# A change to a kernel

A Trainium2 kernel in raw Bass. Each change is traced through the code before it is run; then its result is given, and at the end why.

## The inputs

From the reference program:

~~~python
kernel_name = 'mk_seq_postln_d1_jaxref_r4_3b8f8a'
~~~

The reference program's inputs, by name, type and shape:

~~~text
L0_attn_hidden_states: float32 [8, 512, 512]
L0_attn_in_proj_w: float32 [2048, 512]
L0_attn_conv_w: float32 [1024, 4]
L0_attn_conv_b: float32 [1024]
L0_attn_x_proj_w: float32 [64, 1024]
L0_attn_dt_proj_w: float32 [1024, 32]
L0_attn_dt_proj_b: float32 [1024]
L0_attn_A_log: float32 [1024, 16]
L0_attn_D: float32 [1024]
L0_attn_out_proj_w: float32 [512, 1024]
L0_ffn_gate_w: float32 [8, 512]
L0_ffn_expert_w: float32 [8, 512, 512]
L0_ffn_expert_b: float32 [8, 512]
~~~

## The kernel

This version passes the check below. Parts that the changes do not touch are left out, as marked.

~~~python
from contextlib import ExitStack
import concourse.bass as bass
from concourse import mybir
ALU = mybir.AluOpType
ACT = mybir.ActivationFunctionType
F32 = mybir.dt.float32
U32 = mybir.dt.uint32
I32 = mybir.dt.int32
AX = mybir.AxisListType
P = 128
NB = 8
L = 512
DM = 512
DI = 2 * DM
NS = 16
RANK = DM // 16
TAPS = 4
NE = 8
TOP = 2
KD = DM // P
ND = DI // P
NT = L // P
KX = RANK + 2 * NS
HALF = DI // DM
EPS = 1e-5
TILES = (TOP * L + NE * (P - 1)) // P
BANKS = 2
SLOTS = 17
USES_BANK = ("z", "zb", "moeL", "den", "denF", "out", "outF", "gate", "gateF", "wTF", "count", "wT", "bias", "moe", "x", "xproj", "Ct", "dt")
TURNED = ("yT", "x1T", "xsT", "xsL", "yinit", "yTF", "x1TF")
FIRST_HALF = {"gyF": "gy", "yTF": "yT", "outF": "out", "lnF": "ln1", "x1TF": "x1T", "logF": "logits", "gateF": "gate", "routeF": "route", "wTF": "wT"}
OF_HALF = {v: k for k, v in FIRST_HALF.items()}
STEPS = NS * ND
NH = NT
PAIR = NT // 2
HL = L // 2
FIRST_EXPERTS = 6
KEPT_SLOTS = [15, 16, 0, 1, 14, 15, 16, 0]
GONE = range(NE - 5)
KEPT = range(NE - 5, NE)
LAST_DEN = [(t, e) for t in range(PAIR) for e in range(FIRST_EXPERTS, NE)] + [(t, e) for t in range(PAIR, NT) for e in [*KEPT, *GONE]]
ENGINES = ("sp", "pe", "act", "pool", "dve")
# ... lines 43 to 49 left out
    + per_tile("ln1") + each("x1T", NT) + [("gate",), ("count",), ("place",), ("route",)] + each("scale", TOP * NT) + each("scatter", TOP * NT)
# ... lines 51 to 56 left out
Z = [x for i in range(HALF * NT) for x in (("z", i), ("z2", i))]
ZB = [x for i in range(HALF * NT) for x in (("zb", i), ("zb2", i))]
# ... lines 59 to 68 left out
def tasks(x, alone):
    name, k = x[0], x[-1] if len(x) > 1 else 0
    t = k // HALF if name in ("yT", "gy", "sz") else None
    mm, turn = 0.88, 0.6
    ev = "dve" if alone else "act"
    def silu(name, before_pe, before_act):
        if x[0] != name:
            return []
        own = [(x, "pe", 0.1), ((name + "2", k - 1), "act", 0), ((name, k - 2), "pool", 0.1), ((name, k - 2), "sp", 4)]
        return [("pe", mm, before_pe + [((name + "2", k - 2), "act", 0), ((name, k - 3), "pool", 0)]), ("act", 1.25, own + before_act),
                ("pool", 1.3, [((name + "2", k), "act", 0.1)]), ("sp", 0.5, [(x, "pool", 0.1)])]
    return {
        "fin": [("sp", 0.5, [(("gate", 1), "dve", 8)] if alone else [(("row", 4), "dve", 0)] + [(("moeL", k), "sp", 4) for k in (TILES - 2, TILES - 1)] if k < 2 else [(("store", k - 2), "sp", 3.5)])],
        "next_z": [("sp", 0.5, [(("yT", HALF * NT - 1), "pe", 0.1), (("row", 60 + 12 * k), "dve", 0)])],
        "next_res": [("sp", 0.5, [(("bias", k), "sp", 2.5)])],
        "gather0": [("pool", 1.6, [(("fin", k), "sp", 4)])],
        "gather1": [("pool", 1.6, [(("gather0", k), "pool", 4.5)])],
        "est": [("dve", 1.1, [(("gather1", k), "pool", 4.5)])],
        "ln2": [("act", 1.7, [(("est", k), "dve", 0.1)])],
        "store": [("sp", 0.5, [(("ln2", k), "act", 0.1)])],
        "load_Wo": [("sp", 1.0, [(("sz", 1), "sp", 0)] * (not alone))],
        "load_res": [("sp", 0.5, [(("sz", 1), "sp", 0)] * (not alone))],
        "sz": [("sp", 0.5, [(("gy", k - 2), "pool", 0.1)])],
        "gy": [] if alone else [("pool", 1.4, [(("sz", k), "sp", 5), (("szE", k // HALF), "sp", 8), (("row", 2 * (t + 1) if t is not None else 0), "dve", 0.1)])],
        "yT": [("pe", turn, [(("gy", k), "pool", 0.1), (("out", k // 2 - 2), "pe", 0)] + [(("den", k // 2 - 2), "pe", 0)] * alone), ("act", 0.6, [(x, "pe", 0.1)])],
        "out": [("pe", mm, [(("yT", 2 * k + 1), "act", 0.1), (("load_Wo",), "sp", 11)]), ("dve", 1.8, [(x, "pe", 0.1), (("load_res", k), "sp", 6)])],
        "ln1": [("act", 1.7, [(("out", k), "dve", 0.1)])],
        "x1T": [("pe", turn, [(("ln1", k), "act", 0.1), (("out", k // 2 + 2), "pe", 0)][:1 if alone else 2] if name == "x1T" else []), ("act", 0.6, [(x, "pe", 0.1)])],
        "logits": [("pe", 1.2, [(("x1T", k), "act", 0.1)])],
        "gate": [("pe", 3.0, [(("x1T", t), "act", 0.1) for t in range(NT)])] * (not alone)
                + [("dve", 2.6 - 0.8 * alone, [(x, "pe", 0.1), (("logits", PAIR * k + 1), "pe", 0.1)]), ("act", 0.3, [(x, "dve", 0.1)])],
        "count": [("pe", 2.2, [(("gate",), "dve", 0.1)])],
        "place": [("dve", 1.8, [(("count",), "pe", 0.1)])],
        "route": [("dve", 1.2, [(("place",), "dve", 0), (("gate", k) if alone else ("gate",), "act", 0.1)])],
        "scale": [("act", 0.75, [(("route",), "dve", 0.1), (("store", NT - 1), "sp", 4) if alone else (("z", HALF * NT - 1), "sp", 4)])],
        "scatter": [("pool", 1.1, [(("scale", k), "act", 0.1), (("place",), "dve", 0.1)])],
        "load_E": [("sp", 2.5, [(("place",), "dve", 0.1), (("x", KD - 1), "pe", 0.1), (("x", ND - 1), "pe", 0.1), (("moeL", TILES - 1), "pe", 0.1)])],
        "load_D": [("sp", 0.5, [])],
        "den": den_tasks(x, mm),
# ... lines 108 to 166 left out
def plan(pieces, steps, pace):
    todo, done, rows = {e: [] for e in ENGINES}, {}, {e: [] for e in ENGINES}
    for x in pieces:
        for e, cost, after in tasks(x, not steps):
# ... lines 171 to 176 left out
    halved = steps > STEPS
# ... lines 178 to 234 left out
    while any(todo.values()) or current:
        for e in ENGINES:
            if free[e] > now + 1e-6:
                continue
            ready = steps and main_ready(e)
            if e == "dve" and ready and tokens > 0:
                ready = not any(all(ended(*p) for p in after) for _, _, after in todo["dve"])
            if e == "pe" and ready and not current:
                ready = not any(x[0] in TURNED and following[e, x[0]] == x[1] and may_start(x) and all(ended(*p) for p in after) for x, _, after in todo["pe"])
# ... lines 244 to 289 left out
        self.halved = steps > STEPS
# ... lines 291 to 296 left out
        self.half = {x: sum(self.turned_at[y] == self.turned_at[x] for y in turns[:k]) for x, k in self.turned.items()}
# ... lines 298 to 303 left out
        self.after = {x: (self.blocks[s] + next_blocks[s:s + 1])[k + 1:k + 2] for x, (s, k) in self.place.items()}
        self.rows = {engine: [[(x, share) if engine == "pe" else x for row, x, share in order[engine] if row == k] for k in range(steps or 1)] for engine in ENGINES}
W_Z = [[("Wz", 0)], [("Wz", 1)]]
# ... lines 307 to 309 left out
W_X, W_O = [[("Wx", 0)], [("Wx", 1)]], [[("Wo", 0)], [("Wo", 1)]]
# ... lines 311 to 332 left out
def by_urgency(bonus):
# ... lines 334 to 336 left out
        for e, cost, after in tasks(x, False):
# ... lines 338 to 341 left out
    for key, (_, after) in work.items():
# ... lines 343 to 346 left out
    def tail(key):
# ... lines 348 to 353 left out
SEG_PRO = Segment(by_urgency({"ZB": -95, "Z": 7, "lb": -12, "lW": 135, "px": 47, "ps": -104, "pp": 76, "sk": -47, "py": 6, "pd": 21}), 0.36, W_Z + W_X, W_Z)
# ... lines 355 to 358 left out
LAST_ROWS = [x for t in range(PAIR, NT) for x in [("yT", HALF * t + h) for h in range(HALF)] + [("out", t), ("ln1", t), ("x1T", t), ("logits", t)]]
SEG_LAST = Segment([("load_D", e) for e in GONE] + LAST_ROWS + [("gate", 1), ("route", 1), ("wT", 1)]
# ... lines 361 to 379 left out
class When:
    def __init__(self, seg, b, odd, bank_base, turned_base, w_base, before):
        self.seg, self.b, self.odd, self.turned_base = seg, b, odd, turned_base
        self.d, self.e, self.p = b - 2, b - 1, b + 1
        self.bank_base, self.w_base = bank_base, w_base
        self.tail, self.home, self.before = seg is SEG_LAST, self, before
        self.final = Final(self) if seg is SEG_EPI else None
    def rows(self, engine):
        for step in range(self.seg.steps or 1):
            yield step, self.seg.rows[engine][step]
    def bank(self, piece):
        k = self.seg.use[piece]
        return k % BANKS, self.bank_base + k // BANKS + 1
# ... lines 393 to 404 left out
class Final:
    def __init__(self, home):
        self.seg, self.home, self.tail = home.seg, home, True
        self.b, self.e, self.d, self.odd = NB, NB - 1, NB - 2, NB % 2
    def bank(self, piece):
        return self.home.bank((OF_HALF[piece[0]],) + piece[1:])
# ... lines 411 to 424 left out
def build(nc, hid, hidT, w_inT, conv_w, conv_b, w_xT, w_dtT, dt_b, A_log, D, w_outT, gateT, w_expT, exp_b, ident_c, before_c, ramp_c, out):
    with ExitStack() as ctx:
        def sb(name, shape, dt=F32):
            return ctx.enter_context(nc.sbuf_tensor(name, shape, dt))
        def sem(name):
            return ctx.enter_context(nc.semaphore(name))
        def pair(name):
            return [sem(f"{name}{s}") for s in range(2)]
# ... lines 433 to 436 left out
        before = sb("before", [P, P])
# ... lines 438 to 444 left out
        eps = sb("eps", [P, 1])
        wslot = [sb(f"wslot{s}", [P, KD, DM]) for s in range(2)]
        hT = sb("hidT", [P, KD, L])
        rows = sb("rows", [P, L])
        xdbl, wTs = rows[0:KX, :], rows[KX:P, :]
        side = [sb(f"side{s}", [P, L]) for s in range(2)]
        delta = [sb(f"delta{s}", [P, ND, L]) for s in range(2)]
# ... lines 452 to 459 stand in the diff
        zs = [sb(f"zs{s}", [P, DM]) for s in range(2)]
        spare = [sb(f"spare{s}", [P, DM]) for s in range(2)]
        tokT = sb("tokT", [P, NT, DM])
        res = sb("res", [P, NT, DM])
        st = sb("st", [P, 2, NT, 6])
        mv = sb("mv", [P, 2, NT, 2])
        lnv = sb("lnv", [P, 2, NT])
        rstd = lnv
        less = sb("less", [P, 2, NT])
        shift = sb("shift", [P, 2, NT])
        lg = sb("lg", [P, NT, NE])
        mx = sb("mx", [P, NT, 8])
        mi = sb("mi", [P, NT, 8], U32)
        hit = sb("hit", [P, NT, TOP, NE])
# ... lines 474 to 477 left out
        mix = sb("mix", [P, NT, TOP])
        hit_w = sb("hit_w", [P, NT, TOP, NE])
# ... lines 480 to 491 left out
        def rows_of(w, t):
            return (ysb + spare)[t if w.tail else t % 2][:, :]
# ... lines 494 to 511 left out
        def early_z(t, first, stop):
            if t < PAIR:
                return hT[:, HALF * t + first:HALF * t + stop, :]
            return u[0][:, HALF * t + first:HALF * t + stop, :]
        def part_of(q, halved):
            per = PAIR if halved else NH
            n, c, i = q // per % NS, q // per // NS, q % per
            return n, PAIR * c + i, columns(n, c, halved)[0] + i * P
        def columns(n, c, halved):
            if not halved:
                return 0, L
            first = NS // 2 - n // 2 if c == 0 else 0
# ... lines 524 to 534 stand in the diff
        z_dram = nc.dram_tensor("gate_scratch", (NB, L, DI), F32).ap()
        x1_dram = nc.dram_tensor("x1_scratch", (NB, L, DM), F32).ap()
        xs_dram = nc.dram_tensor("sorted_tokens", (TILES * P, DM), F32).ap()
        ys_dram = nc.dram_tensor("sorted_results", (TILES * P, DM), F32).ap()
        conv_in = sem("conv_in")
        const_in = sem("const_in")
        negA_ready = sem("negA_ready")
# ... lines 542 to 557 left out
        bank_taken = [sem(f"bank_taken{s}") for s in range(BANKS)]
# ... lines 559 to 570 left out
        dbu_done = sem("dbu_done")
        scan_done = sem("scan_done")
        hT_done = sem("hT_done")
        acc_done = sem("acc_done")
        turned_full = sem("turned_full")
        turned_taken = sem("turned_taken")
        z_ready = sem("z_ready")
        zsig_step = sem("zsig_step")
        gy_done = sem("gy_done")
        res_ready = sem("res_ready")
        st_done = pair("st_done")
        mv_ready = pair("mv_ready")
        less_ready = pair("less_ready")
        lnv_ready = pair("lnv_ready")
        rstd_ready = pair("rstd_ready")
        shift_ready = pair("shift_ready")
        x1_ready = sem("x1_ready")
        mix_ready = sem("mix_ready")
        staged = sem("staged")
        route_step = sem("route_step")
        last_step = pair("last_step")
        gap_ready = sem("gap_ready")
# ... lines 593 to 601 left out
        gathered = [sem(f"gathered{t}") for t in range(NT)]
        out_ready = sem("out_ready")
        last_ready = sem("last_ready")
        out_stored = [sem(f"out_stored{t}") for t in range(NT)]
        seen, seen_sp, seen_pool = sem("seen"), sem("seen_sp"), sem("seen_pool")
# ... lines 607 to 620 left out
        def slot_of(w, s):
            if s < 2:
                return wslot[s][:, :, :]
            if s >= SLOTS - 2:
                return hT[:, :, :] if s == SLOTS - 2 else u[1 - w.odd][:, KD:2 * KD, :]
            if s < 4:
                return delta[w.odd if w.tail else 1 - w.odd][:, (s - 2) * KD:(s - 1) * KD, :]
            if s == SLOTS - 3:
                return u[1 - w.odd][:, 0:KD, :] if w.seg is SEG_EPI else res[:, :, :]
# ... lines 630 to 636 stand in the diff
        def tokens_of(w, k, b):
            slot, come, tiles_in = tile_slot(k)
            return zs[slot][:, :], xs_in[slot], b * (16 * tiles_in) + 16 * come
        def results_of(w, k, b):
            slot, come, tiles_in = tile_slot(k)
            return ysb[slot][:, :], ys_stored[slot], b * (16 * tiles_in) + 16 * come
        blk = ctx.enter_context(nc.Block())
        @blk.sync
        def _(sync):
# ... lines 646 to 678 left out
            def piece(w, x):
                name = x[0]
                block, used_up = block_of(x)
                if name == "fin":
                    t = x[1]
                    if t < 2 or w.tail:
                        for k in range(2):
                            slot, _, tiles_in = tile_slot(k)
# ... lines 687 to 881 left out
        def _(pe):
# ... lines 883 to 901 left out
            def turned_piece(w, x):
# ... lines 903 to 916 left out
                elif name == "yT":
                    t, h = x[1] // HALF, x[1] % HALF
                    pe.wait_ge(gy_done, w.e * (HALF * NT) + (x[1] + 1))
                    for k in range(KD):
                        mm = nc.tensor.transpose(ps[:, tok(k)], y[1 - w.odd][:, t, (h * KD + k) * P:(h * KD + k + 1) * P], ident[:, :])
                elif name == "x1T":
                    t = x[1]
                    pe.wait_ge(x1_ready, w.e * NT + (t + 1))
                    for k in range(KD):
                        mm = nc.tensor.transpose(ps[:, tok(k)], res[:, t, tok(k)], ident[:, :])
                elif name in ("xsT", "xsL"):
                    k = x[1]
                    rows, come, count = tokens_of(w, k, w.e if name == "xsT" else w.d)
                    pe.wait_ge(come, count)
                    for i in range(KD):
                        mm = nc.tensor.transpose(ps[:, tok(i)], rows[:, tok(i)], ident[:, :])
                mm.then_inc(turned_full, 1)
            def piece(w, x, share):
# ... lines 935 to 946 left out
                if block:
                    slot_w, loads = w.weights(block)
                    W = slot_of(w if loads is not None else w.before, slot_w)
# ... lines 950 to 953 left out
                if name == "x":
# ... lines 955 to 961 left out
                    mm = accumulate(ps[:, :], lambda k: W[:, k, tok(j % KD)], lambda k: hT[:, k, :], KD, share)
                elif name == "xproj":
# ... lines 964 to 972 left out
                    if w.seg is SEG_FIRST:
                        mm = accumulate(ps[0:KX, :], lambda k: w_x(True)[:, k, :], lambda k: u[1 - w.odd][:, k, :], ND, share)
                    else:
                        mm = accumulate(ps[:, :], w_x_wide, lambda k: u[1 - w.odd][:, k, :], ND, share)
                elif name == "Ct":
# ... lines 978 to 980 left out
                    for t in range(NT):
                        mm = nc.tensor.matmul(ps[:, t * NS:(t + 1) * NS], rows[:, tok(t)], ident[:, RANK + NS:KX], start=True, stop=True)
                elif name == "dt":
# ... lines 984 to 988 left out
                    mm = nc.tensor.matmul(ps[:, :], w_rows[:, j * P:(j + 1) * P], rows[:, :], start=True, stop=True)
                elif name in ("z", "zb"):
# ... lines 991 to 993 left out
                    mm = accumulate(ps[:, :], lambda k: hT[:, k, tok(t)], lambda k: W[:, k, :], KD, share)
                elif name == "out":
# ... lines 996 to 1001 left out
                    mm = accumulate(ps[:, :], lambda k: y_turned(w, HALF * t + k // KD)[:, tok(k % KD)],
                                    lambda k: slot_of(w.home, 2 + k // KD)[:, k % KD, :], ND, share)
                elif name == "gate":
                    pe.wait_ge(turned_taken, w.turn(("x1T", NT - 1))[2])
                    for t in range(NT):
                        mm = accumulate(ps[:, t * NE:(t + 1) * NE], lambda k: x1_turned(w, t)[:, tok(k)], lambda k: gate[:, k, :], KD)
                elif name == "logits":
                    t = x[1]
                    pe.wait_ge(turned_taken, w.turn(("x1T", t))[2])
                    mm = accumulate(ps[:, t * NE:(t + 1) * NE], lambda k: x1_turned(w, t)[:, tok(k)], lambda k: gate[:, k, :], KD)
                elif name == "wT":
                    first, end_t, g = group_of(x)
                    pe.wait_ge(wt_ready, w.e + 1 + g)
                    for t in range(first, end_t):
                        mm = nc.tensor.matmul(ps[0:NE, tok(t)], wt[:, t, :], ident[:, :], start=True, stop=True)
                elif name == "bias":
# ... lines 1018 to 1020 left out
                    mm = nc.tensor.matmul(ps[:, :], wTs[:, tok(t)], expb, start=True, stop=True)
                elif name == "count":
                    pe.wait_ge(hits_ready, w.e + 1)
                    for t in range(NT):
                        mm = nc.tensor.matmul(ps[:, NT * NE:(NT + 1) * NE], ones[:, :], hits[:, t, :], start=(t == 0), stop=(t == NT - 1))
                    for i in range(NT):
                        mm = nc.tensor.matmul(ps[:, i * NE:NT * NE], (ones if i else before)[:, :], hits[:, 0:NT - i, :],
                                              start=(i == 0), stop=(i == NT - 1))
                elif name == "moe":
# ... lines 1030 to 1032 left out
                    mm = accumulate(ps[:, :], lambda i: tokT[:, k % NT, tok(i)], lambda i: W[:, i, :], KD, share)
                elif name in ("den", "denF"):
# ... lines 1035 to 1038 left out
                    mm = accumulate(ps[:, :], lambda i: x1_turned(final, t)[:, tok(i)], lambda i: W[:, i, :], KD, share)
                elif name == "moeL":
# ... lines 1041 to 1043 left out
                    mm = accumulate(ps[:, :], lambda i: side[k % 2][:, tok(i)], lambda i: W[:, i, :], KD, share)
                if share == SHARES.get(name, 1) - 1 and not (name == "logits" and x[1] % PAIR < PAIR - 1):
                    mm.then_inc(bank_full[s], 1)
            def period(w):
                first = w.seg is SEG_PRO
                for step, pieces in w.rows("pe"):
# ... lines 1050 to 1053 left out
                    elif w.seg.steps and step in w.seg.part_at and not first:
                        state_part(w.b - 1, q + NS * NH, False, first, turns)
                    for x, share in pieces:
                        piece(w, x, share)
            def last(w):
                for q in range(NS * NH - PAIR, NS * NH):
                    state_part(NB - 1, q, True, False, w.turned_base)
                period(w)
            periods(pe, period, last)
        @blk.scalar
        def _(act):
            for j in range(KD):
                act.dma_start(delta[0][:, 0:KD, tok(j)], block_src(("Wx", 0))[:, :, tok(j)]).then_inc(head_w[j], 16)
            nc.scalar.preload_act_table_set("natural_log_exp_and_others")
            act.wait_ge(conv_in, 32)
            act.wait_ge(zeros_ready, 2)
            def normalize(mean_ready, count, base, t, rows, ready):
                act.wait_ge(mean_ready, count)
                nc.scalar.activation(lnv[:, base, t:t + 1], mv[:, base, t, 1:2], ACT.Ln, bias=eps[:, 0:1]).then_inc(lnv_ready[base], 1)
                nc.scalar.activation(less[:, base, t:t + 1], mv[:, base, t, 0:1], ACT.Copy, scale=-1.0).then_inc(less_ready[base], 1)
                act.wait_ge(lnv_ready[base], count)
                nc.scalar.activation(rstd[:, base, t:t + 1], lnv[:, base, t:t + 1], ACT.Exp, scale=-0.5).then_inc(rstd_ready[base], 1)
                act.wait_ge(rstd_ready[base], count)
                act.wait_ge(less_ready[base], count)
                nc.scalar.activation(shift[:, base, t:t + 1], less[:, base, t:t + 1], ACT.Copy, scale=rstd[:, base, t:t + 1]).then_inc(shift_ready[base], 1)
                act.wait_ge(shift_ready[base], count)
                nc.scalar.activation(rows, rows, ACT.Identity, bias=shift[:, base, t:t + 1], scale=rstd[:, base, t:t + 1]).then_inc(ready, 1)
            def piece(w, x):
                name = x[0]
                if name in FIRST_HALF:
# ... lines 1084 to 1091 left out
                if name in TURNED:
                    slot, half, count = w.turn(x)
                    ps = turned_slot(w, slot, half)
                    act.wait_ge(turned_full, count)
                if name == "xproj" and w.p > 1:
                    sb, vb = w.bank(("bias", NT - 1))
                    act.wait_ge(bank_full[sb], vb)
                    nc.scalar.activation(wTs[0:NE, :], w_rows[KX:KX + NE, DM:DI], ACT.Copy).then_inc(weights_cleared, 1)
# ... lines 1100 to 1106 left out
                elif name == "sig":
                    j, base = x[1], w.p * (3 * ND) + 3 * x[1]
# ... lines 1109 to 1116 left out
                elif name == "sig2":
                    j, base = x[1], w.p * (3 * ND) + 3 * x[1]
# ... lines 1119 to 1155 left out
                elif name in ("z", "zb"):
# ... lines 1157 to 1165 left out
                    base = b * (3 * HALF * NT) + 3 * i
                    a = side[i % 2][:, :]
                    nc.scalar.activation(a, ps[:, :], ACT.Exp, scale=-1.0).then_inc(zsig_step, 1)
                    nc.scalar.activation(zs[i % 2][:, :], ps[:, :], ACT.Copy).then_inc(bank_taken[s], 1)
                elif name in ("z2", "zb2"):
                    i, base = x[1], (w.p if name == "z2" else w.b) * (3 * HALF * NT) + 3 * x[1]
                    a = side[i % 2][:, :]
                    act.wait_ge(zsig_step, base + 1)
                    nc.scalar.activation(a, a, ACT.Ln, bias=1.0).then_inc(zsig_step, 1)
                    act.wait_ge(zsig_step, base + 2)
                    nc.scalar.activation(a, a, ACT.Exp, scale=-1.0).then_inc(zsig_step, 1)
                elif name == "xsL":
                    nc.scalar.activation(side[x[1] % 2][:, :], ps, ACT.Copy).then_inc(turned_taken, 1)
                elif name == "x1T":
                    nc.scalar.activation(x1_turned(w, x[1]), ps, ACT.Copy).then_inc(turned_taken, 1)
                elif name == "yT":
                    nc.scalar.activation(y_turned(w, x[1]), ps, ACT.Copy).then_inc(turned_taken, 1)
                elif name == "xsT":
                    nc.scalar.activation(tokT[:, x[1] % NT, :], ps, ACT.Copy).then_inc(turned_taken, 1)
                elif name == "ln1":
                    normalize(mv_ready[0], w.e * NT + (x[1] + 1), 0, x[1], res[:, x[1], :], x1_ready)
                elif name == "ln2":
                    normalize(mv_ready[1], w.d * NT + (x[1] + 1), 1, x[1], rows_of(w, x[1]), out_ready)
                elif name == "fln2":
                    normalize(mv_ready[0], w.b * NT + (x[1] + 1), 0, x[1], res[:, x[1], :], last_ready)
                elif name == "scale":
                    i = x[1]
                    if i == 0:
                        act.wait_ge(mix_ready, w.e + 1)
                        act.wait_ge(x1_ready, w.e * NT + NT)
                        act.wait_ge(gy_done, w.e * (HALF * NT) + HALF * NT)
                        for k in range(2):
                            act.wait_ge(z_stored[k], (w.b + 2) * (16 * NT) if w.seg in (SEG_TWO, SEG_FULL) else NB * (16 * NT))
                    nc.scalar.activation(stage[i], res[:, i // TOP, :], ACT.Copy, scale=mix[:, i // TOP, i % TOP:i % TOP + 1]).then_inc(staged, 1)
                elif name == "gate":
                    first, end_t, g = group_of(x)
                    act.wait_ge(gap_ready, w.e + 1 + g)
                    nc.scalar.activation(eg[:, first:end_t], gap[:, first:end_t], ACT.Exp).then_inc(eg_ready, 1)
                elif name in ("moe", "moeL"):
                    rows, stored, count = results_of(w, x[1], w.e if name == "moe" else w.d)
                    if x[1] >= 2:
                        act.wait_ge(stored, count - 16)
# ... lines 1208 to 1210 left out
                    nc.scalar.activation(rows, ps[:, :], ACT.Copy).then_inc(bank_taken[s], 1)
                elif name == "wT":
                    first, end_t, _ = group_of(x)
                    nc.scalar.activation(wTs[0:NE, first * P:end_t * P], ps[0:NE, first * P:end_t * P], ACT.Copy).then_inc(bank_taken[s], 1)
            def load_half_B(w, m):
                cols = slice(m // NS * HL, (m // NS + 1) * HL)
                act.wait_ge(dbu_done, w.b * (NS * ND) + (m - 1) * (ND // 2))
                act.dma_start(Bbc[m % 2][:, cols], b_dram[w.b, m % NS:m % NS + 1, cols].broadcast_to((P, HL))).then_inc(b_loaded[m % 2], 16)
# ... lines 1219 to 1228 stand in the diff
                if w.seg is SEG_PRO:
                    act.wait_ge(negA_ready, 2)
                for step, pieces in w.rows("act"):
                    if w.seg.steps:
                        decay(w, step)
                    if w.seg.halved and step % ND == 0 and step // ND + 1 < w.seg.states:
                        load_half_B(w, step // ND + 1)
                    if step == 1 and w.b > 2 and w.seg.steps:
# ... lines 1237 to 1242 left out
        def _(pool):
            def piece(w, x):
                if x[0] == "gyF":
# ... lines 1246 to 1249 left out
                    nc.gpsimd.tensor_tensor(y_half, y_half, y[1 - w.odd][:, t, part], ALU.mult).then_inc(gy_done, 1)
# ... lines 1251 to 1259 left out
                elif x[0] in ("gather0", "gather1"):
                    t, c = x[1], ("gather0", "gather1").index(x[0])
                    if t == 0 and c == 0:
                        for k in range(2):
                            slot, _, tiles_in = tile_slot(k)
# ... lines 1265 to 1304 left out
            def period(w):
                for step, pieces in w.rows("pool"):
# ... lines 1307 to 1317 left out
                    elif w.seg.halved and j % 2 == 0:
# ... lines 1319 to 1323 left out
                        pool.wait_ge(scan_done, w.b * (NS * ND) + (k // 2 * 6 - 6 if k < 4 else 2 * k - 6))
                        nc.gpsimd.tensor_tensor(half_dbu[k % 4].rearrange("p (k t) -> p k t", k=2), u[w.odd][:, j:j + 2, cols],
                                                Bbc[n % 2][:, cols].unsqueeze(1).broadcast_to((P, 2, HL)), ALU.mult).then_inc(dbu_done, 1)
# ... lines 1327 to 1332 left out
        def _(dve):
            nc.vector.memset(w_rows[:, :], 0.0).then_inc(zeros_ready, 1)
            nc.vector.memset(rows[:, :], 0.0).then_inc(zeros_ready, 1)
            nc.vector.memset(eps[:, :], EPS).then_inc(pads_ready, 1)
            nc.vector.memset(ysb[0][:, :], 0.0).then_inc(pads_ready, 1)
            nc.vector.memset(ones[:, :], 1.0).then_inc(pads_ready, 1)
            dve.wait_ge(pads_ready, 3)
            def state_part(b, q, halved, odd, first):
                n, t, _ = part_of(q, halved)
                y_part = y[odd][:, t, :]
                dve.wait_ge(hT_done, b * (NS * NH) + (q + 1))
                if not (first and n == 0):
                    dve.wait_ge(acc_done, b * (NS * NH) + (q + 1 - (PAIR if halved else NH)))
                nc.vector.scalar_tensor_tensor(y_part, hTp[q % 2][:, :], Ct[odd][:, t, n:n + 1], y_part, ALU.mult, ALU.add).then_inc(acc_done, 1)
            ROUTE_STEPS = 2 * NT + 11
            def statistics(e, base, t, rows):
                nc.vector.bn_stats(st[:, base, t, :], rows).then_inc(st_done[base], 1)
                dve.wait_ge(st_done[base], e * NT + (t + 1))
                dve.sem_inc(seen, 1)
                nc.vector.bn_aggr(mv[:, base, t, :], st[:, base, t, :]).then_inc(mv_ready[base], 1)
            def piece(w, x):
                name = x[0]
                if name in FIRST_HALF:
                    piece(w.final, (FIRST_HALF[name],) + x[1:])
                    return
                if name in ("Ct", "out", "gate", "bias", "den", "denF"):
                    s, v = w.bank(x)
                    ps = bank[s]
                    dve.wait_ge(bank_full[s], v)
                if name == "x":
                    j = x[1]
                    s, v = w.bank(x)
                    dve.wait_ge(tap0_done, w.p * ND + (j + 1))
                    for k in range(1, TAPS):
# ... lines 1367 to 1370 left out
                        tap.then_inc(bank_taken[s] if k == TAPS - 1 else tap_done, 1)
                elif name == "skip" and w.seg is SEG_FIRST:
# ... lines 1373 to 1377 left out
                    nc.vector.tensor_scalar(side[j % 2][:, :], u[1 - w.odd][:, j, :], dskip[:, j:j + 1], None, ALU.mult).then_inc(xd_ready, 1)
                elif name == "yinit" and w.seg is SEG_FIRST:
                    j = x[1]
                    slot, half, count = w.turn(x)
                    dve.wait_ge(turned_full, count)
                    nc.vector.tensor_copy(y[1 - w.odd][:, :, j * P:(j + 1) * P], hTp[slot][:, half * 512:(half + 1) * 512].rearrange("p (t d) -> p t d", t=NT)).then_inc(turned_taken, 1)
                elif name == "dt" and w.seg is SEG_FIRST:
                    j, d = x[1], delta[1 - w.odd][:, x[1], :]
                    dve.wait_ge(sp_ready, w.p * ND + (j + 1))
                    nc.vector.tensor_tensor(d, d, third(w, j), ALU.add).then_inc(delta_ready, 1)
                elif name == "Ct":
                    if w.seg is SEG_FIRST:
                        dve.wait_ge(negA_ready, 1)
                        nc.vector.tensor_scalar(negA[:, :, :], negA[:, :, :], -1.0, None, ALU.mult).then_inc(negA_ready, 1)
                    nc.vector.tensor_copy(Ct[1 - w.odd][:, :, :], ps[:, 0:NT * NS].rearrange("p (t n) -> p t n", t=NT)).then_inc(bank_taken[s], 1)
                elif name == "out":
                    t = x[1]
                    dve.wait_ge(res_in[t], w.e * 16 + 16)
                    nc.vector.tensor_tensor(res[:, t, :], ps[:, :], res[:, t, :], ALU.add).then_inc(bank_taken[s], 1)
                    dve.wait_ge(bank_taken[s], v)
                    statistics(w.e, 0, t, res[:, t, :])
                elif name in ("den", "denF"):
                    t, e = LAST_DEN[x[1]] if name == "den" else (x[1] % PAIR, x[1] // PAIR)
                    dve.wait_ge(wt_ready, NB + t // PAIR)
                    before = [i for i in range(x[1]) if LAST_DEN[i][0] == t] if name == "den" else []
                    if before:
                        sl, vl = w.bank(("den", before[-1]))
                        dve.wait_ge(bank_taken[sl], vl)
                    elif name == "den" and t < PAIR:
                        sl, vl = w.before.bank(("denF", PAIR * (FIRST_EXPERTS - 1) + t))
                        dve.wait_ge(bank_taken[sl], vl)
                    elif name == "denF" and e > 0:
                        sl, vl = w.bank(("denF", x[1] - PAIR))
                        dve.wait_ge(bank_taken[sl], vl)
                    nc.vector.scalar_tensor_tensor(res[:, t, :], ps[:, :], wt[:, t, e:e + 1], res[:, t, :], ALU.mult, ALU.add).then_inc(bank_taken[s], 1)
                elif name == "fest":
                    t = x[1]
                    s, v = w.bank(("bias", t))
                    dve.wait_ge(bank_taken[s], v)
                    statistics(w.b, 0, t, res[:, t, :])
                elif name == "est":
                    t = x[1]
                    dve.wait_ge(gathered[t], w.d * (16 * TOP) + 16 * TOP)
                    statistics(w.d, 1, t, rows_of(w, t))
                elif name == "gate":
                    first, end_t, g = group_of(x)
                    n, ts = end_t - first, slice(first, end_t)
                    step_done, base = (route_step, w.e * ROUTE_STEPS) if len(x) == 1 else (last_step[g], 0)
                    nc.vector.tensor_copy(lg[:, ts, :], ps[:, first * NE:end_t * NE].rearrange("p (t e) -> p t e", t=n)).then_inc(bank_taken[s], 1)
                    dve.wait_ge(bank_taken[s], v)
                    dve.sem_inc(seen, 1)
                    for t in range(first, end_t):
                        nc.vector.max(mx[:, t, :], lg[:, t, :]).then_inc(step_done, 1)
                    for t in range(first, end_t):
                        dve.wait_ge(step_done, base + (t - first + 1))
                        dve.sem_inc(seen, 1)
                        nc.vector.max_index(mi[:, t, :], mx[:, t, :], lg[:, t, :]).then_inc(step_done, 1)
                    nc.vector.tensor_tensor(gap[:, ts], mx[:, ts, 1], mx[:, ts, 0], ALU.subtract).then_inc(gap_ready, 1)
                    dve.wait_ge(step_done, base + 2 * n)
                    nc.vector.tensor_tensor(hit[:, ts, :, :], ramp[:, 0:NE].unsqueeze(1).unsqueeze(1).broadcast_to((P, n, TOP, NE)),
                                            mi[:, ts, 0:TOP].unsqueeze(3).broadcast_to((P, n, TOP, NE)), ALU.is_equal).then_inc(step_done, 1)
                    dve.wait_ge(step_done, base + (2 * n + 1))
                    nc.vector.tensor_reduce(hits[:, ts, :], hit[:, ts, :, :].rearrange("p t k e -> p t e k"), AX.X, ALU.add).then_inc(hits_ready, 1)
                elif name == "place":
                    base = w.e * ROUTE_STEPS + (2 * NT + 1)
# ... lines 1443 to 1447 left out
                    dve.wait_ge(route_step, base)
# ... lines 1449 to 1463 left out
                    dve.wait_ge(route_step, base + 5)
                    nc.vector.tensor_scalar(tile_expert[:, :], owner[:, :], float(NE - 1), None, ALU.min).then_inc(owner_ready, 1)
                    dve.wait_ge(route_step, base + 6)
                    with nc.allow_low_precision(reason="whole numbers below 2 ** 24"):
                        nc.vector.tensor_reduce(place[:, 1 - w.odd, :, :], hit_row[:, :, :, :], AX.X, ALU.add).then_inc(place_ready, 1)
                elif name == "route":
                    first, end_t, g = group_of(x)
                    n, ts = end_t - first, slice(first, end_t)
                    step_done, base = (route_step, w.e * ROUTE_STEPS + (2 * NT + 8)) if len(x) == 1 else (last_step[g], 2 * n + 1)
                    dve.wait_ge(eg_ready, w.e + 1 + g)
                    nc.vector.tensor_scalar(den[:, ts], eg[:, ts], 1.0, None, ALU.add).then_inc(step_done, 1)
                    dve.wait_ge(step_done, base + 1)
                    nc.vector.reciprocal(mix[:, ts, 0], den[:, ts]).then_inc(step_done, 1)
                    dve.wait_ge(step_done, base + 2)
                    nc.vector.tensor_tensor(mix[:, ts, 1], eg[:, ts], mix[:, ts, 0], ALU.mult).then_inc(mix_ready, 1)
                    dve.wait_ge(mix_ready, w.e + 1 + g)
                    nc.vector.tensor_tensor(hit_w[:, ts, :, :], hit[:, ts, :, :], mix[:, ts, :].unsqueeze(3).broadcast_to((P, n, TOP, NE)),
                                            ALU.mult).then_inc(step_done, 1)
                    dve.wait_ge(step_done, base + 3)
                    nc.vector.tensor_reduce(wt[:, ts, :], hit_w[:, ts, :, :].rearrange("p t k e -> p t e k"), AX.X, ALU.add).then_inc(wt_ready, 1)
                elif name == "bias":
                    t = x[1]
                    if w.seg is not SEG_LAST:
                        dve.wait_ge(staged, w.e * (TOP * NT) + TOP * (t + 1))
                    else:
                        sl, vl = w.bank(last_den(t)[0])
                        dve.wait_ge(bank_taken[sl], vl)
                    nc.vector.tensor_tensor(res[:, t, :], ps[:, :], res[:, t, :], ALU.add).then_inc(bank_taken[s], 1)
            def period(w):
                first = w.seg is SEG_PRO
                for step, pieces in w.rows("dve"):
                    n, j = step // ND, step % ND
                    k = w.seg.sum_at.get(step, 0)
                    if w.seg.steps and step in w.seg.sum_at and k >= 0:
                        state_part(w.b, k, w.seg.halved, w.odd, first)
                    elif w.seg.steps and step in w.seg.sum_at and not first:
                        state_part(w.b - 1, k + NS * NH, False, 1 - w.odd, first)
                    if w.seg.steps and not w.seg.halved:
# ... lines 1502 to 1510 stand in the diff
                        kept = columns(n % NS, 0, True)[1] - 1
                        dve.wait_ge(exp_done, w.b * (NS * ND) + (step // 2 * 2 + 2))
                        dve.wait_ge(dbu_done, w.b * (NS * ND) + (step // 2 + 1))
                        dve.wait_ge(hT_done, w.b * (NS * NH) + (n - 1) * (NH if n < 2 else PAIR))
                        nc.vector.tensor_tensor_scan(hst[n % 2][:, j, start:stop], decay_of(step, True), half_dbu[step // 2 % 4][:, step % 2 * HL:(step % 2 + 1) * HL],
                                                     hst[n % 2][:, j, kept:kept + 1] if c else 0.0, ALU.mult, ALU.add).then_inc(scan_done, 1)
                    for x in pieces:
                        piece(w, x)
            def last(w):
# ... lines 1520 to 1522 left out
                for t in range(PAIR, NT):
                    state_part(NB - 1, NS * NH - NT + t, True, 1, False)
                    dve.wait_ge(acc_done, NB * (NS * NH) - (NT - 1 - t))
                    for h in range(HALF):
                        part = slice(h * DM, (h + 1) * DM)
                        nc.vector.tensor_tensor(y[1][:, t, part], y[1][:, t, part], y[0][:, t, part], ALU.mult).then_inc(gy_done, 1)
# ... lines 1529 to 1563 left out
~~~

## The check

Each version is built for the chip and then run in the instruction-level simulator with its race detector on. The run must end, and the outputs must be finite and agree with the reference within bounds. A version can fail by a data race, a semaphore race, a deadlock, NaN or inf, wrong values, a read of memory that it has not written, or a refusal by the build. The simulator fills memory that was never written with NaN and refuses most reads of bytes that still belong to an earlier tile.

## Change 1, to the kernel above

~~~diff
--- before.py
+++ after.py
@@ -452,8 +452,8 @@
         u = [sb(f"u{s}", [P, ND, L]) for s in range(2)]
         Bbc = [sb(f"Bbc{s}", [P, L]) for s in range(2)]
         first_dbu = sb("first_dbu", [P, 2, L])
-        decay_sb = sb("decay_sb", [P, 2, L])
-        half_dbu = [buf[:, k, :] for buf in (first_dbu, decay_sb) for k in range(2)]
+        spare_dbu = sb("spare_dbu", [P, DI])
+        half_dbu = [first_dbu[:, k, :] for k in range(2)] + [spare_dbu[:, k * L:(k + 1) * L] for k in range(2)]
         hst = [sb(f"hst{s}", [P, ND, L]) for s in range(2)]
         Ct = [sb(f"Ct{s}", [P, NT, NS]) for s in range(2)]
         y = [sb(f"y{s}", [P, NT, DI]) for s in range(2)]
@@ -524,11 +524,11 @@
             return first, first + HL
         def decay_of(step, halved):
             if halved:
-                return dA[:, step // 2 % 2, step % 2 * HL:(step % 2 + 1) * HL]
-            return (decay_sb if step // 2 % 2 else dA)[:, step % 2, :]
+                return dA[step // 2 % 2][:, step % 2 * HL:(step % 2 + 1) * HL]
+            return dA[step % 2][:, :]
         def dbu_row(n, j):
             return first_dbu[:, j, :] if j < 2 else hst[n % 2][:, j, :]
-        dA = ctx.enter_context(nc.psum_tensor("dA", [P, 2, L], F32))
+        dA = [ctx.enter_context(nc.psum_tensor(f"dA{s}", [P, L], F32)) for s in range(2)]
         hTp = [ctx.enter_context(nc.psum_tensor(f"hTp{s}", [P, DI], F32)) for s in range(2)]
         bank = [ctx.enter_context(nc.psum_tensor(f"bank{s}", [P, 512], F32)) for s in range(BANKS)]
         b_dram = nc.dram_tensor("b_scratch", (NB, NS, L), F32).ap()
@@ -630,7 +630,7 @@
             buf = (delta[1 - w.odd], u[0], u[1], hst[0], hst[1])[(s - 4) // 2]
             return buf[:, s % 2 * KD:(s % 2 + 1) * KD, :]
         def turned_slot(w, slot, half):
-            return dA[:, slot, :] if w.seg is SEG_LAST else hTp[slot][:, half * 512:(half + 1) * 512]
+            return dA[slot][:, :] if w.seg is SEG_LAST else hTp[slot][:, half * 512:(half + 1) * 512]
         NCONST = 9
         def tile_slot(k):
             return k % 2, k // 2 + 1, (TILES + 1 - k % 2) // 2
@@ -1219,10 +1219,10 @@
             def decay(w, step):
                 n, j, halved = step // ND % NS, step % ND, w.seg.halved
                 cols = slice(step // STEPS * HL, (step // STEPS + 1) * HL) if halved else slice(0, L)
-                scans = max(step - 2, -1) if halved else step - 3
+                scans = max(step - 2, -1) if halved else step - 1
                 if step < ND:
                     act.wait_ge(u_ready, w.b * ND + (j + 1))
-                if not (w.seg is SEG_PRO and step < 4) and not (halved and step % 2):
+                if not (w.seg is SEG_PRO and step < 2) and not (halved and step % 2):
                     act.wait_ge(scan_done, w.b * (NS * ND) + scans)
                 nc.scalar.activation(decay_of(step, halved), delta[w.odd][:, j, cols], ACT.Exp, scale=negA[:, j, n:n + 1]).then_inc(exp_done, 1)
             def period(w):
@@ -1502,9 +1502,9 @@
                         tile = n * ND + j + 1
                         dve.wait_ge(exp_done, w.b * (NS * ND) + tile)
                         dve.wait_ge(dbu_done, w.b * (NS * ND) + tile)
-                        if j == 0 and not (first and n < 2):
+                        if not (first and n < 2):
                             dve.wait_ge(hT_done, w.b * (NS * NH) + (n - 1) * NH)
-                        nc.vector.tensor_tensor_scan(hst[n % 2][:, j, :], decay_of(step, False), dbu_row(n, j), 0.0, ALU.mult, ALU.add).then_inc(scan_done, 1)
+                        nc.vector.tensor_tensor_scan(hst[n % 2][:, j, :], dA[j % 2][:, :], dbu_row(n, j), 0.0, ALU.mult, ALU.add).then_inc(scan_done, 1)
                     elif w.seg.halved:
                         c = n // NS
                         start, stop = columns(n % NS, c, True)
~~~

### Trace

1. The diff in order.
- Hunk 1: `decay_sb` [P, 2, L] goes and `spare_dbu` [P, DI] comes. `half_dbu` keeps four entries: two of `first_dbu`, two of `spare_dbu`.
- Hunk 2: `decay_of` now returns `dA[step // 2 % 2]` with a half of the columns when halved, else `dA[step % 2]`. `dA` becomes a list of two [P, L] PSUM tensors.
- Hunk 3: `turned_slot` indexes the list for SEG_LAST.
- Hunk 4: the ACT wait for the unhalved decay goes from `step - 3` to `step - 1`, and the PRO exemption from `step < 4` to `step < 2`.
- Hunk 5: the DVE wait on `hT_done` is issued for every j, and the scan reads `dA[j % 2]`.

2. Space and shapes. `decay_sb` held 2 * 512 * 4 = 4096 bytes per partition; `spare_dbu` holds 1024 * 4 = 4096. SBUF does not grow. In PSUM each `dA` tensor is 512 fp32 = 2048 bytes, one bank. `hTp` is two tensors of 1024 fp32, four banks, and `bank` is two more. The sum is 2 + 4 + 2 = 8 banks, the whole of PSUM as before. `half_dbu[2]` is `spare_dbu[:, 0:512]` and `half_dbu[3]` is `spare_dbu[:, 512:1024]`, both [P, 512]. The pool's `rearrange("p (k t) -> p k t", k=2)` makes 2 x 256 of either, which matches HL = 256.

3. Does the scan read the buffer that the activation wrote? ACT writes `decay_of(step, False)` = `dA[step % 2]`; DVE reads `dA[j % 2]` with `j = step % ND`. ND is 8, so step 9 gives j = 1 and both name `dA[1]`; step 126 gives j = 6 and both name `dA[0]`. The read waits for `exp_done` at `b * 128 + n * ND + j + 1`, which is step + 1. The names and the order agree.

4. Can ACT overwrite a decay still being scanned? Step s reuses the buffer of step s - 2, whose scan brings `scan_done` to b * 128 + s - 1. The wait is `step - 1`, the exact value.
- PRO steps 0 and 1 skip the wait; each is the first decay in its buffer. Step 2 waits for 1: scan 0 is done.
- Step 64 waits for 63: scan 62 is done.
- Step 127 waits for 126: scan 125 is done.
- In the next period, step 0 waits for b * 128 - 1, so scan 126 of the previous period, the last on `dA[0]`, is done. Step 1 waits for b * 128, which includes scan 127 on `dA[1]`.

The old slack of four buffers went together with the old `step - 3`. The increment sits on the scan itself, so it marks completion rather than issue.

5. Do ACT and DVE meet in one PSUM bank? The Trainium skill's page on PSUM says that two engines on one bank and quadrant at once raise an error, whichever columns they touch. While scan s - 1 reads one `dA`, ACT writes the other, and the two are separate 2 KiB banks. Writing s into the bank of s - 2 follows that scan's completion by step 4, and reading follows `exp_done`. No overlap is left in the unhalved periods.

6. The halved period, entered from an unhalved one. Steps 0 and 1 write the two halves of `dA[0]`; only step 0 waits, for `max(-2, -1)` = -1, hence b * 128 - 1. The previous period now ends with step 126 on `dA[0]` and step 127 on `dA[1]`. Count b * 128 - 1 covers step 126, and `dA[0]` is free for both halves. Step 2 writes `dA[1]` and waits for b * 128 + 0, which covers step 127. Step 4 returns to `dA[0]` and waits for 2, so scans 0 and 1 are done. Step 254 waits for 252, so scans 250 and 251 are done, and those used `dA[254 // 2 % 2]` = `dA[1]` as well. DVE waits for `step // 2 * 2 + 2` exps, so it starts on a bank only after both halves are written. The new parity at the border holds with an unchanged wait.

7. `half_dbu` in the halved period. Entry k % 4 is written by the pool after `scan_done` reaches -6 for k = 0, 1, then 0 for k = 2, 3, then 2k - 6. For k = 0 the old user of `first_dbu[:, 0, :]` is step 120 and of row 1 step 121; count 122 of 128 covers both. For k = 2 and 3 the target is `spare_dbu`, which in the printed lines has no other user, so the wait is more than is needed. For k = 4 the wait is 2: scans 0 and 1, the readers of entry 0, are done. The reader takes `half_dbu[step // 2 % 4]` after `dbu_done` passes `step // 2 + 1`, so the bytes are written before the read.

8. Dropping `j == 0` from the `hT_done` condition. The threshold `(n - 1) * NH` does not depend on j, so for j = 1..7 it was already met at j = 0 of the same n. It can neither block nor loosen anything. PRO with n < 2 is still exempt.

9. `turned_slot` for SEG_LAST: `dA[slot][:, :]` is [P, 512], the shape of the other arm, and the slot's address range is the one the old `dA[:, slot, :]` gave. The transposes write `ps[:, tok(k)]` for k < 4, 512 columns, one bank. The halved scans on `dA` keep their old layout, so the order of those scans against the PE is not moved by this diff. The turn waits themselves are partly left out.

10. Can the shorter lead lock up? ACT at row r + 3 now needs scan r + 1, where it needed scan r before. A DVE piece in row r that waits for an ACT piece in row r + 3 would then close a cycle: DVE does not reach scan r + 1, and ACT does not pass decay r + 3. The rows come from `plan`, and `main_ready`, which sets how far ACT may lead there, is left out. The diff does not change it. The printed part shows that the plan asks whether the pieces a piece depends on have ended, but not the lead. This suspicion stays open; no printed pair of rows shows such a cycle.

11. Operands. The scan has one PSUM input (`dA`) and one SBUF tensor input (`first_dbu`, `spare_dbu` or `hst`), within the rule of at most one PSUM tensor input for VectorE. ACT writes fp32 to PSUM, a 4-byte dtype. The pool's halved multiply touches only SBUF: `first_dbu` or `spare_dbu`, `u`, `Bbc`. Every printed user of the old `decay_sb` name and of the three-index `dA` is rewritten; left-out lines cannot be checked.

12. Weighing. Buffers, parity and waits were changed together, and each count is exact. The riskiest new access is the ACT write of `dA[step % 2]` two steps after its last use, closed by `scans = ... step - 1`. The remaining danger is a lock-up from a plan that lets ACT lead by three rows, which no printed line establishes. The forecast is a pass, with deadlock as the main alternative.

Verdict before the run: it passes the check (chance of passing: 77 in 100).

### Result

The version passed the check. It also gave the right result on a Trainium2 chip.

## Why change 1 passed

A near version failed with a data race:

~~~text
RaceCondition: Single-core race (core 0)
WRITE(squares) without proper synchronization with prior op READ(squares) which is DVE instruction #1821, but this WRITE is only synchronized with DVE instructions through #1819.
Prior Instruction I-28650 : DVE TensorScalarPtr wait:S[hT_done]>=452 out=[dt.float32@hst1_set+3079:[[4096, 128], [1, 256]]] in=[dt.float32@dA1_set:[[512, 128], [1, 256]], 0, dt.float32@squares_set+512:[[1024, 128], [1, 256]]] op0=AluOpType.mult reverse0=False op1=AluOpType.add reverse1=False apply_transpose=False is_tensor_scalar_addr=False is_scalar_tensor_tensor=True is_tensor_tensor_scan=True negate_second_output=False  update:S[scan_done]++1
[cut]
~~~

From that version to this one (the hunks that bear on the fault; 8 others are left out):

~~~diff
--- before.py
+++ after.py
@@ -453,6 +453,6 @@
         Bbc = [sb(f"Bbc{s}", [P, L]) for s in range(2)]
         first_dbu = sb("first_dbu", [P, 2, L])
-        squares = sb("squares", [P, DI])
-        half_dbu = [first_dbu[:, k, :] for k in range(2)] + [squares[:, k * L:(k + 1) * L] for k in range(2)]
+        spare_dbu = sb("spare_dbu", [P, DI])
+        half_dbu = [first_dbu[:, k, :] for k in range(2)] + [spare_dbu[:, k * L:(k + 1) * L] for k in range(2)]
         hst = [sb(f"hst{s}", [P, ND, L]) for s in range(2)]
         Ct = [sb(f"Ct{s}", [P, NT, NS]) for s in range(2)]
@@ -1069,16 +1068,8 @@
             act.wait_ge(conv_in, 32)
             act.wait_ge(zeros_ready, 2)
-            def normalize(t, rows, count, base, from_rows, ready):
-                less_t, mv_t = less[:, base, t:t + 1], mv[:, base, t, 1:2]
-                if from_rows:
-                    nc.scalar.activation(squares[:, 0:DM], rows, ACT.Copy, scale=-1.0 / DM, accum_out=less_t).then_inc(less_ready[base], 1)
-                else:
-                    nc.scalar.activation(less_t, mv[:, base, t, 0:1], ACT.Copy, scale=-1.0 / DM).then_inc(less_ready[base], 1)
-                act.wait_ge(less_ready[base], count)
-                nc.scalar.activation(squares[:, DM:DI], rows, ACT.Square, bias=less_t, accum_out=mv_t).then_inc(squared[base], 1)
-                act.wait_ge(squared[base], count)
-                scaled_rows(t, rows, count, base, 1.0 / DM, ready)
-            def scaled_rows(t, rows, count, base, share, ready):
-                nc.scalar.activation(lnv[:, base, t:t + 1], mv[:, base, t, 1:2], ACT.Ln, bias=eps[:, 0:1], scale=share).then_inc(lnv_ready[base], 1)
+            def normalize(mean_ready, count, base, t, rows, ready):
+                act.wait_ge(mean_ready, count)
+                nc.scalar.activation(lnv[:, base, t:t + 1], mv[:, base, t, 1:2], ACT.Ln, bias=eps[:, 0:1]).then_inc(lnv_ready[base], 1)
+                nc.scalar.activation(less[:, base, t:t + 1], mv[:, base, t, 0:1], ACT.Copy, scale=-1.0).then_inc(less_ready[base], 1)
                 act.wait_ge(lnv_ready[base], count)
                 nc.scalar.activation(rstd[:, base, t:t + 1], lnv[:, base, t:t + 1], ACT.Exp, scale=-0.5).then_inc(rstd_ready[base], 1)
@@ -1193,20 +1184,9 @@
                     nc.scalar.activation(tokT[:, x[1] % NT, :], ps, ACT.Copy).then_inc(turned_taken, 1)
                 elif name == "ln1":
-                    sl, vl = w.bank(("out", x[1]))
-                    act.wait_ge(bank_taken[sl], vl)
-                    normalize(x[1], res[:, x[1], :], w.e * NT + (x[1] + 1), 0, False, x1_ready)
+                    normalize(mv_ready[0], w.e * NT + (x[1] + 1), 0, x[1], res[:, x[1], :], x1_ready)
                 elif name == "ln2":
-                    t, count = x[1], w.d * NT + (x[1] + 1)
-                    if w.tail:
-                        act.wait_ge(mv_ready, t + 1)
-                        nc.scalar.activation(less[:, 1, t:t + 1], mv[:, 1, t, 0:1], ACT.Copy, scale=-1.0).then_inc(less_ready[1], 1)
-                        scaled_rows(t, rows_of(w, t), count, 1, 1.0, out_ready)
-                    else:
-                        act.wait_ge(gathered[t], w.d * (16 * TOP) + 16 * TOP)
-                        normalize(t, rows_of(w, t), count, 1, True, out_ready)
+                    normalize(mv_ready[1], w.d * NT + (x[1] + 1), 1, x[1], rows_of(w, x[1]), out_ready)
                 elif name == "fln2":
-                    sl, vl = w.bank(("bias", x[1]))
-                    act.wait_ge(bank_taken[sl], vl)
-                    normalize(x[1], res[:, x[1], :], w.b * NT + (x[1] + 1), 0, False, last_ready)
+                    normalize(mv_ready[0], w.b * NT + (x[1] + 1), 0, x[1], res[:, x[1], :], last_ready)
                 elif name == "scale":
                     i = x[1]
~~~

The near version shows the break. There `half_dbu` entries 2 and 3 were halves of `squares`, which `normalize` also used as scratch: `squares[:, 0:DM]` and `squares[:, DM:DI]`. The message's prior read is a halved scan: `hst1` offset 3079 is j = 6 plus column 7, so n = 3, step 30, and `squares` offset 512 is entry 30 // 2 % 4 = 3. The cut text does not name the writer. It is likely the ACT `Square` into `squares[:, DM:DI]`: the Pool's reuse at k = 19 waits for 32 scans, which covers step 30, while neither `ln1`'s wait for `bank_taken` nor `ln2`'s wait for `gathered` is a wait for that scan.

Here `spare_dbu` has no printed user but `half_dbu`, and `normalize` writes only `lnv`, `less`, `rstd`, `shift` and `rows`. The mean and variance come from DVE through `mv_ready`.

The other risk is two decay buffers instead of four. `scans = max(step - 2, -1) if halved else step - 1` keeps it right: in the unhalved periods step s reuses the buffer of s - 2, whose scan makes the count s - 1.

The rule, from the message and the code: a write must follow completion of every earlier read of those bytes, and a scratch shared by two engines has no such wait by itself.

The trace in hindsight. Steps 4 and 7 decided it: exact counts for two `dA` buffers, and `spare_dbu` with no other printed user. Step 10 is false in "where it needed scan r before": the old count at row r + 3 is `step - 3` = r, so the last scan needed was r - 1. Step 10's open doubt, a lock-up, is settled by the pass for this plan; it rested on left-out `main_ready`. Step 9 also rested on left-out turn waits and on an address range that no line prints; the pass shows no fault from them in the simulator but does not show that the address range is the old one, and the run gave the right result on the chip.

To carry over. When a buffer becomes the ring for another engine's operands, list every writer of its bytes, scratch outputs included, and check that each waits for the last scan that reads them; when a ring shrinks, recount each wait from the new reuse distance.
